# A change to a kernel

A Trainium2 kernel in raw Bass. Each change is traced through the code before it is run; then its result is given, and at the end why.

## The inputs

From the reference program:

~~~python
kernel_name = 'mk_adaln_d2_jaxref_r8_933ce2'
~~~

The reference program's inputs, by name, type and shape:

~~~text
L0_attn_hidden_states: float32 [1, 1024, 256]
L0_attn_q_a_w: float32 [192, 256]
L0_attn_q_a_ln_w: float32 [192]
L0_attn_q_b_w: float32 [3072, 192]
L0_attn_kv_a_w: float32 [1088, 256]
L0_attn_kv_a_ln_w: float32 [64]
L0_attn_kv_b_w: float32 [4096, 64]
L0_attn_o_w: float32 [256, 2048]
L0_attn_sp_q_w: float32 [256, 256]
L0_attn_sp_k_w: float32 [256, 256]
L0_attn_sp_v_w: float32 [256, 256]
L0_attn_sp_o_w: float32 [256, 256]
L0_attn_gate_w: float32 [2, 256]
L0_attn_gate_b: float32 [2]
L0_ffn_Wg: float32 [8, 256, 256]
L0_ffn_Wu: float32 [8, 256, 256]
L0_ffn_Wd: float32 [8, 256, 256]
L0_ffn_Wr: float32 [256, 8]
L0_ffn_temperature: float32 [1]
L0_c: float32 [1, 256]
L0_wmod: float32 [256, 1536]
L1_attn_Wq: float32 [256, 256]
L1_attn_bq: float32 [256]
L1_attn_Wk: float32 [256, 256]
L1_attn_bk: float32 [256]
L1_attn_Wv: float32 [256, 256]
L1_attn_bv: float32 [256]
L1_attn_Wo: float32 [256, 256]
L1_attn_bo: float32 [256]
L1_ffn_shared_w1: float32 [2, 256, 176]
L1_ffn_shared_b1: float32 [2, 176]
L1_ffn_shared_w2: float32 [2, 176, 256]
L1_ffn_shared_b2: float32 [2, 256]
L1_ffn_routed_w1: float32 [16, 256, 176]
L1_ffn_routed_b1: float32 [16, 176]
L1_ffn_routed_w2: float32 [16, 176, 256]
L1_ffn_routed_b2: float32 [16, 256]
L1_ffn_centroids: float32 [16, 256]
L1_ffn_bias: float32 [16]
L1_c: float32 [1, 256]
L1_wmod: float32 [256, 1536]
~~~

## The kernel

This version passes the check below. Parts that the changes do not touch are left out, as marked.

~~~python
import math
import numpy as np
import concourse.bass as bass
from concourse import mybir
F32 = mybir.dt.float32
F32R = mybir.dt.float32r
BF16 = mybir.dt.bfloat16
ALU = mybir.AluOpType
ACT = mybir.ActivationFunctionType
AX = mybir.AxisListType.X
T, D, NT = 1024, 256, 8
H = 16
NE0, NE1, NS1, FF1 = 8, 16, 2, 176
NF = 25
NEG = -1e30
SC0 = 192.0 ** -0.5
G_LO = float(np.float32(0.5 - np.log(4.0 / 3.0)))
G_C = float(np.float32(1.0 / np.e))
def pair_half(l, w):
    quad, half = (w // 4, w // 2 % 2) if l == 0 else (w // 2 % 4, w // 8)
    return 2 * quad + w % 2, half
# ... lines 22 to 30 stand in the diff
        count[step[0]] = count.get(step[0], 0) + 1
        number[step] = count[step[0]]
    return number
def max_steps():
    return [(a, j, kh, 512) for a in range(2) for j in range(4) for kh in range(2)]
def attention_order(lag, at_begin, at_step, evac):
    order, due, n, nu, nh, nk = [], [], 0, 16, 2, 2 * NT
    def steps_of(u):
        return [("max", u, *s) for s in max_steps()]
    def run_due():
        for d in [d for d in due if d[0] <= n]:
            due.remove(d)
            order.extend(d[1])
            if d[2]:
                due.extend((n + k, s, False) for k, s in d[2])
    def unit_head(u):
        return [("neg", u)], [("tr", u), ("row", u)]
    neg, row = unit_head(0)
    order += neg + row
    for u in range(nu):
        todo = steps_of(u + 1) if u + 1 < nu else []
        total, given = len(todo), 0
        begin, last_max = 3 * (u % 2), nk - 5
        order += at_begin(u)
        ready = []
        for k in range(nk):
# ... lines 57 to 63 left out
            for _ in range(due_now // 2):
# ... lines 65 to 70 left out
            for _ in range(due_now):
# ... lines 72 to 84 left out
def main_order():
    chunks = []
    out = [(kind, i) for i in range(NT) for kind in ("ctx", "cadd")]
    def at_begin(u):
        if u % 2 == 0 and u // 2 + 1 < 8:
            chunks.extend(("prep", u // 2 + 1, i) if i is not None else None for i in PREP_TIMES)
        return [("keys", 1)] if u == 0 else []
# ... lines 92 to 102 left out
def pattern_order():
    lead = 6
    maxima = [("max", w, j, kh) for w in range(16) for j in range(4) for kh in range(2)]
# ... lines 106 to 108 left out
    def one_max():
        n = 128 - len(maxima)
        order.append(maxima.pop(0))
# ... lines 112 to 115 left out
    for n in range(16 + lead):
# ... lines 117 to 119 left out
        for _ in range(2 if n < 4 else 1):
# ... lines 121 to 123 left out
    for s in range(128):
        u, kt, pr = s // 16, s % 16 // 2, s % 2
        order.append(("st", u, pr, kt))
# ... lines 127 to 131 left out
        if maxima:
            one_max()
            if not maxima:
                order.append(("shift", 15))
        elif first:
            order.append(first.pop(0))
        if product is not None:
            order.append(("product", product, 1))
        if pr == 1:
            behind.append((s + 3, ("pv", u, kt)))
            if kt == 7:
                behind.append((s + 6, ("evac", u)))
        order.extend(b[1] for b in behind if b[0] == s)
    order.extend(b[1] for b in sorted(behind) if b[0] > 127)
    order.extend(first)
    return order
def experts_order():
    order = [("up", x, 0, m) for x in range(2) for m in range(2)] + [("second",)]
    order += [("up", x, 1, m) for x in range(2) for m in range(2)]
    order += [("down", 0, i) for i in range(NT)] + [("mod",)]
    for x in range(2, 8):
        for half in range(2):
            for m in range(2):
                order.append(("up", x, half, m))
                order += [("down", x - 1, 4 * half + 2 * m + i) for i in range(2)]
# ... lines 157 to 163 stand in the diff
        order.append(maxima.pop(0))
        w, n = order[-1][1], len(pair_max(1, order[-1][1]))
        left = sum(m[1] == w for m in maxima)
        if left == 0:
            order.append(("neg", w))
        if left == n - 2 and w:
            order.append(("shift", w - 1))
    for n in range(lead):
        one_max()
        if n % 2 and beside:
            order.append(beside.pop(0))
        done += 1
    for s, (w, pr, kt) in enumerate(steps):
        order.append(("st", w // 2, pr, kt))
        if s == 1:
            order.append(("clear",))
        while maxima and done < lead + s + 1 + min(s, 32) // 4:
            one_max()
# ... lines 182 to 188 stand in the diff
        order.extend(b[1] for b in behind if b[0] == s)
    order.extend(b[1] for b in sorted(behind) if b[0] >= len(steps))
    return order
R0, R1, R2, R3, Q0, Q1 = ("rope", 0), ("rope", 1), ("rope", 2), ("rope", 3), ("lat", 0), ("lat", 1)
PREP = (
    ((R0, "product"),), ((R0, "swap"),), ((R0, "turn"),),
    ((R0, "high"), (Q0, "product")), ((R0, "low"), (Q0, "high")), ((Q0, "low"),),
    ((R1, "product"),), ((R1, "swap"),), ((R1, "turn"),),
    ((R1, "high"), (R2, "product")), ((R2, "swap"), (R1, "low")), ((R2, "turn"),),
    ((R2, "high"), (Q1, "product")), ((Q1, "high"), (R2, "low")), ((Q1, "low"),),
    ((R3, "product"),), ((R3, "swap"),), ((R3, "turn"),), ((R3, "high"),), ((R3, "low"),),
)
FIRST = (R0, R1, R2, Q0, Q1, R3)
def program(nc, a, out):
    def sem(name):
        return nc.alloc_semaphore(name)
    base = [16512]
    def size_of(shape, dt):
        return (int(np.prod(shape[1:])) * (2 if dt == BF16 else 4) + 31) // 32 * 32
    def sb(name, shape, dt, at=None):
        if at is None:
            at = base[0]
            base[0] += size_of(shape, dt)
        return nc.alloc_sbuf_tensor_at(name, list(shape), dt, offset=at)
    class Region:
        def __init__(self, at):
            self.at = at
        def sb(self, name, shape, dt):
            t = nc.alloc_sbuf_tensor_at(name, list(shape), dt, offset=self.at)
            self.at += size_of(shape, dt)
            assert self.at <= 229344, (name, self.at)
            return t
    wide = [nc.alloc_psum_tensor(f"bank{2 * i}", [128, 2, 512], F32) for i in range(2)]
    bank = [wide[i // 2][:, i % 2, :] for i in range(4)] + [nc.alloc_psum_tensor(f"bank{i}", [128, 512], F32)[:] for i in range(4, 8)]
    x = sb("x", [128, NT, D], F32)
    hT = sb("hT", [128, 2, T], F32)
    HTP = base[0]
    hTh = sb("hTh", [128, 2, T], F32R)
    hTl = sb("hTl", [128, 2, T], F32R)
# ... lines 228 to 230 left out
    idb = sb("idb", [128, 128], BF16)
    maskq = sb("maskq", [128, 128], BF16)
    maskk = sb("maskk", [128, 128], BF16)
    dmask = sb("dmask", [11, 4, 128], F32)
    esum4 = sb("esum4", [128, 68], F32)
    nm = sb("nm", [128, 2, 8], F32)
# ... lines 237 to 240 left out
    gab = sb("gab", [128, 4, D], F32)
    HN = base[0]
    hn = sb("hn", [128, 2, D], F32)
# ... lines 244 to 247 left out
    mp = sb("mp", [128, 3, 2, 4, 2], F32)
# ... lines 249 to 253 left out
    PHASE = base[0]
    A = Region(PHASE)
    KV = A.at
    cosT = A.sb("cosT", [128, T], F32)
    sinT = A.sb("sinT", [128, T], F32)
    W0A = A.at
    w0a = A.sb("w0a", [128, 2, 258], F32)
    WSP = A.at
    wsp = A.sb("wsp", [128, 4, 2, 256], F32)
    WKPE = A.at
# ... lines 264 to 269 left out
    MP = Region(A.at)
    L = Region(A.at)
    A.at += 6144
    LNW = A.at
    lnw = A.sb("lnw", [128, 256], F32)
    qmTa = A.sb("qmTa", [128, T], F32)
    qmTb = A.sb("qmTb", [128, T], F32)
    kvT = A.sb("kvT", [128, T], F32)
# ... lines 278 to 280 left out
    pctx = sb("pctx", [128, NT, D], F32, at=HTP)
    raw = sb("raw", [128, NT, 256], F32, at=HTP + 4 * NT * D)
    OTa = [sb(f"OTa{i}", [128, 512], F32, at=HTP + 4 * NT * D + 2048 * i) for i in range(2)]
    S0 = A.at
    PB = Region(S0 + 64 * 1024)
    Pb = [PB.sb(f"Pb{i}", [128, 512], F32) for i in range(9)]
    PBE = PB.at
    vx = PB.sb("vx", [128, NT, 16 * 17], F32)
    qst2 = sb("qstr", [128, 8, T], F32R, at=S0)
    kst2 = sb("kstr", [128, 8, T], F32R, at=S0 + 32 * 1024)
    PJ = Region(S0 + 64 * 1024)
    stg2 = [sb(f"stgr{i}", [128, 2, T], F32R, at=PJ.at + 8 * 1024 * i) for i in range(2)]
    qbn = sb("qbn", [128, 16, 192], F32, at=S0 + 48 * 1024)
    kvbk = sb("kvbk", [128, 16, 64], F32, at=S0 + 60 * 1024)
    owT = sb("owT", [128, 16, 256], F32, at=S0 + 16 * 1024)
    kvbv = sb("kvbv", [128, 16, 64], F32, at=KV)
    C = Region(WKPE)
# ... lines 298 to 306 left out
    mc = [sb("mc0", [128, 4, 128], F32R, at=HN), L.sb("mc1", [128, 4, 128], F32R)]
    Pbp = Pb[:9] + [sb(f"Pb{i}", [128, 512], F32, at=HTP + 12 * 1024 + 2048 * (i - 12)) for i in (12, 13)]
    S2 = Region(S0)
    QKh, QKl = [[None] * 4, [None] * 4], [[None] * 4, [None] * 4]
    for QK, part in ((QKh, "h"), (QKl, "l")):
        for i2 in range(2):
            for n in range(2):
                for i in (2 * i2, 2 * i2 + 1):
                    QK[n][i] = S2.sb(f"qk{n}{part}{i}", [128, T], F32R)
    M0 = Region(WSP)
    t12 = M0.sb("t12", [128, 2, 512], F32)
    Rt = M0.sb("Rt", [128, 512], F32)
    hn1 = sb("hn1", [128, 4, D], F32, at=WSP)
    M1 = Region(W0A)
    mrow = [M1.sb(f"mrow{i}", [128, 512], BF16) for i in range(2)]
    M1 = Region(LNW)
# ... lines 323 to 325 left out
    M2 = Region(PBE - 2048)
    OTm = [M2.sb(f"OTm{i}", [128, 512], F32) for i in range(2)]
    Pbm = Pb[:8] + [M2.sb(f"Pb{i}", [128, 512], F32) for i in range(9, 12)]
    assert M2.at <= PBE + 8 * 1088
    Ps = [MP.sb(f"Ps{i}", [128, 512], F32) for i in range(3)] + [sb("Ps3", [128, 512], F32, at=HN)]
    cT0 = sb("cT0", [128, 4, 2, 128], F32, at=HTP + 12 * 1024)
    cT = sb("cT1", [128, 4, 2, 128], F32, at=S0)
    cTt = sb("cTt1", [128, 4, D], F32, at=S0 + 4096)
    F = Region(PHASE)
    G = Region(S0)
    wraw = G.sb("wraw", [128, 2, 6 * 256], F32)
    wr = G.sb("wr", [128, 2, 8], F32)
    tmpr = G.sb("tmpr", [128, 2], F32)
    G = Region(S0 + 32 * 1024)
    wh = [G.sb("wh0", [128, 6 * 256], F32R)]
    wl = [G.sb("wl0", [128, 6 * 256], F32R)]
    gz = G.sb("gz", [128, 8, 64], F32)
    G = Region(S0 + 16 * 1024)
    wh += [G.sb("wh1", [128, 6 * 256], F32R)]
    wl += [G.sb("wl1", [128, 6 * 256], F32R)]
    sg = G.sb("sg", [128, 2, 512], F32)
    G = Region(S0 + 48 * 1024)
    g64 = G.sb("g64", [128, 3, NT * 64], F32)
    wm1 = G.sb("wm1", [128, 2, 1536], F32)
    scb1 = G.sb("scb1", [128, 2, 128], F32)
    gt1 = G.sb("gt1", [128, 2, 256], F32)
    acc0 = F.sb("acc0", [128, NT, D], F32)
    w1a = F.sb("w1a", [128, 4, 2, 256], F32)
# ... lines 354 to 360 stand in the diff
    assert F.at <= S0
    E = Region(S0 + 16 * 1024)
    cen = E.sb("cen", [128, 2, 16], F32)
    bib = E.sb("bib", [128, 16], F32)
    b1c = E.sb("b1c", [128, NF], F32)
    b2r = E.sb("b2r", [18, 256], F32)
    selt = E.sb("selt", [128, NF * 128], BF16)
    wr1 = E.sb("wr1", [128, 4, 512], F32)
    v1h = [E.sb(f"v1h{i}", [128, 512], F32R) for i in range(4)]
    v1l = [E.sb(f"v1l{i}", [128, 512], F32R) for i in range(4)]
    gc = E.sb("gc", [128, NT, 113], F32)
    g3 = E.sb("g3", [128, T], BF16)
    gT = E.sb("gT", [18, T], F32)
    sgm = E.sb("sgm", [128, 3, 128], F32)
    gb3 = E.sb("gb3", [128, NT, 16], BF16)
    pad = E.sb("pad", [128, 2, NT, 24], F32)
    top = E.sb("top", [128, NT, 8], F32)
    ngt = E.sb("ngt", [128, NT], F32)
    rl = E.sb("rl", [128, 2, 512], F32)
    hg = E.sb("hg", [128, 2, 512], F32)
    h1h = [E.sb(f"h1h{i}", [128, T], F32R) for i in range(2)]
    h1l = [E.sb(f"h1l{i}", [128, T], F32R) for i in range(2)]
    fin = E.sb("fin", [128, 2, 512], F32)
    scratch = [nc.dram_tensor("scratch", (512, 2, T), F32, kind="Internal").ap(),
               nc.dram_tensor("scratch1", (512, 2, T), F32, kind="Internal").ap()]
# ... lines 386 to 443 left out
    def dve_stats(e, n, half):
        hs = slice(4 * half, 4 * half + 4)
# ... lines 446 to 459 left out
    def dve_rs(e, n, half):
        hs = slice(4 * half, 4 * half + 4)
        e.wait_ge(sd_ok, 2 * n + half + 1)
        e.reciprocal(rs[:, hs], sd[:, hs]).then_inc(rs_ok, 1)
    def act_sd(e, n, half):
        hs = slice(4 * half, 4 * half + 4)
# ... lines 466 to 486 left out
    def act_hT(e, n, half):
        layer, s0 = n // 2, 6 * (n % 2)
        cs = slice(half * 512, half * 512 + 512)
        e.wait_ge(ht_mm, 8 * n + 4 * half + 4)
        for k in range(2):
            e.activation(hT[:, k, cs], turn_bank(n, half, k)[:], ACT.Identity, bias=modc[:, layer, s0 + k:s0 + k + 1],
                         scale=modc[:, layer, s0 + 2 + k:s0 + 3 + k]).then_inc(hT_ok, 1)
# ... lines 494 to 496 left out
    def dve_hTl(e, n, half):
        cs = slice(half * 512, half * 512 + 512)
# ... lines 499 to 512 left out
    def pe_project(e, l, blk, half):
# ... lines 514 to 516 left out
        cs = slice(half * 512, half * 512 + 512)
# ... lines 518 to 536 left out
    def act_project2(e, l, blk, half):
        n, m = BLOCKS[blk]
        i, z = 2 * blk + half, blk % 2
        cs = slice(half * 512, half * 512 + 512)
# ... lines 541 to 545 left out
    def dve_project2(e, l, blk, half):
        n, m = BLOCKS[blk]
        i, z = 2 * blk + half, blk % 2
        cs = slice(half * 512, half * 512 + 512)
# ... lines 550 to 561 left out
    def sp_stack2(e, l, g):
# ... lines 563 to 567 left out
        for n, (st, parts) in enumerate(((qst2, (0, 1, 0)), (kst2, (0, 0, 1)))):
            for par in range(2):
                rows = scratch[l][n * 256 + 32 * p0:n * 256 + 32 * p1, :, :].rearrange(
                    "(p a d) c t -> a c d p t", a=2, d=16)
                for row, part in zip((0, 16, 48), parts):
                    row += 64 * par
                    e.dma_start(st[row:row + 16, p0:p1, :].bitcast(F32), rows[par, part]).then_inc(stacked[g], 16)
    def pool_stack2(e, l, hps):
        n = (hps.start, 8 + 2 * hps.start)[l]
        for par in range(2):
            r, top = (slice(64 * par + 32, 64 * par + 32 + rows) for rows in (16, 2))
            for st, value in ((qst2, 1.0 * l), (kst2, 1.0 - l)):
# ... lines 580 to 586 left out
        if l:
            for par in range(2):
                e.dma_start(kst2[64 * par + 34:64 * par + 37, hps, :],
# ... lines 590 to 604 left out
    def value_columns(i):
        return vx[:, i, :].rearrange("p (h c) -> p h c", c=17)[:, :, 0:16]
    def pool_vx_ones(e, l):
        e.memset(vx[:].rearrange("p i (h c) -> p (i h) c", c=17)[:, :, 16:17], 1.0).then_inc(vx_one, 1)
# ... lines 609 to 628 left out
    def act_raw(e):
        for i in range(NT):
# ... lines 631 to 634 left out
            e.activation(junk[:, 0:192], bank[(i + 2) % 4][:, 0:192], ACT.Square, scale=192.0 ** -0.5, accum_out=ss[:, i, 0:1])
            e.activation(junk[:, 192:256], bank[(i + 2) % 4][:, 192:256], ACT.Square, scale=0.125,
# ... lines 637 to 641 left out
    def dve_scales(e, step):
        if step == 0:
# ... lines 644 to 646 left out
            e.tensor_tensor(gw_[:], gw_[:], gsb[:].unsqueeze(1).to_broadcast([128, NT, 2]), ALU.add).then_inc(gat_v, 1)
            e.wait_ge(gat_v, 1)
            e.tensor_reduce(gm_[:], gw_[:], AX, ALU.max).then_inc(gat_v, 1)
            e.wait_ge(gat_v, 2)
            e.tensor_tensor(gw_[:], gw_[:], gm_[:].unsqueeze(2).to_broadcast([128, NT, 2]),
# ... lines 652 to 655 left out
        else:
            e.wait_ge(gat_s, 1)
            e.tensor_reduce(gm_[:], gw_[:], AX, ALU.add).then_inc(gat_v, 1)
# ... lines 659 to 661 left out
            e.tensor_tensor(gat[:], gw_[:], gm_[:].unsqueeze(2).to_broadcast([128, NT, 2]), ALU.mult).then_inc(gat_v, 1)
    def act_scales(e):
# ... lines 664 to 666 left out
        e.activation(gw_[:], gw_[:], ACT.Exp).then_inc(gat_s, 1)
    def pool_latents(e):
# ... lines 669 to 674 left out
        e.tensor_tensor(kvx[:], raw[:, :, 192:256], rq[:, :, 1:2].to_broadcast([128, NT, 64]), ALU.mult).then_inc(kvx_ok, 1)
        for i in range(NT):
# ... lines 677 to 679 left out
            e.tensor_tensor(qkv[:, z, 0:192], raw[:, i, 0:192], rq[:, i, 0:1].to_broadcast([128, 192]), ALU.mult)
            e.tensor_tensor(qkv[:, z, 192:320].rearrange("p (a c) -> p a c", a=2),
                            raw[:, i, 192:256].unsqueeze(1).to_broadcast([128, 2, 64]),
                            rq[:, i, 1:2].unsqueeze(2).to_broadcast([128, 2, 64]), ALU.mult).then_inc(qkv_ok, 1)
    def pe_latents(e, i):
        z = i % 2
        js = slice(i % 4 * 128, i % 4 * 128 + 128)
# ... lines 687 to 695 left out
    def act_latents(e, half):
        cs = slice(half * 512, half * 512 + 512)
# ... lines 698 to 707 left out
    def pe_fold(e, step):
# ... lines 709 to 727 left out
        else:
            rows, _, h0, c0 = fold_rows(g - 4)
# ... lines 730 to 738 left out
    def act_fold(e, step):
# ... lines 740 to 745 left out
        else:
            rows, dst, h0, _ = fold_rows(g - 4)
            e.activation(dst[0:rows, h0:h0 + 8, :].rearrange("p h c -> p (h c)"), bank[7][0:rows, :],
                         ACT.Copy).then_inc(fold_ok, 1)
    def cols(half):
        return slice(half * 512, half * 512 + 512)
    PATTERN, MAIN, CAUSAL = pattern_order(), main_order(), causal_order()
    NO_M = numbered(MAIN)
    def tile_table(order, banks_at):
        out, had, n = {}, {}, 0
        for s in order:
            if s[0] == "st":
                banks = banks_at(s[1])
                b = banks[n % len(banks)]
                out[s] = (n, b, had.get(b))
                had[b] = n
                n += 1
        return out
    def max_table(order, banks):
        out, had, n = {}, {}, 0
        for s in order:
            if s[0] == "max":
                b = banks[n % len(banks)]
                out[s] = (b, had.get(b))
                had[b] = n
# ... lines 771 to 787 left out
    neg_ok, st_mm, exp_ok, pv_mm, ot_ok = ([sem(f"{n}16"), sem(f"{n}m")] for n in (
        "neg_ok", "st_mm", "exp_ok", "pv_mm", "ot_ok"))
    mx_mm, mp_ok, tr_mm, b6_ok, neg_v, ev_v, clear_ok, mcat_ok = (sem(n) for n in (
        "mx_mm", "mp_ok", "tr_mm", "b6_ok", "neg_v", "ev_v", "clear_ok", "mcat_ok"))
    def dve_neg(e, u, last):
        dst, low = mcat[:, u % 2, :, 3:7], mcat[:, u % 2, :, 7:11]
        e.wait_ge(mp_ok, last)
        e.tensor_reduce(dst, mp[:, u % 3, :, :, :], AX, ALU.max, negate=True).then_inc(neg_v, 1)
        e.wait_ge(neg_v, 2 * u + 1)
        e.tensor_copy(mbf[:], dst).then_inc(neg_v, 1)
        e.wait_ge(neg_v, 2 * u + 2)
        e.tensor_tensor(low, dst, mbf[:], ALU.subtract).then_inc(neg_ok[1], 1)
    def pe_tr(e, u, before):
        e.wait_ge(neg_ok[1], u + 1)
        if before:
            e.wait_ge(b6_ok, before)
        for h in range(2):
            last = e.transpose(bank[6][0:11, 128 * h:128 * h + 128], mcat[:, u % 2, h, :], idf[:])
        last.then_inc(tr_mm, 1)
    def masked_row(e, o, h):
        return e.tensor_tensor(
            o.rearrange("p (j c) -> p j c", j=4),
            bank[6][0:11, 128 * h:128 * h + 128].unsqueeze(1).to_broadcast([11, 4, 128]), dmask[:], ALU.mult)
    rp_mm, rp_sw, rp_cos, rp_sin, rp_sum, rp_hi, rp_lo, lt_mm, lt_hi, lt_lo, key_hi, key_lo = (sem(n) for n in (
# ... lines 812 to 817 stand in the diff
        slot_, turn_ = 1, 0
        if l_ == 0:
            slot_free = [None, None]
            tile_free = {4: (lat_ok, LAT_ALL), 5: (lat_ok, LAT_ALL), 7: (fold_ok, 6)}
        else:
            ring_free = slot_free
            slot_free = [(hT_ok, 12), (hT_ok, 12)]
            tile_free = {4: (pj_low, 16), 5: (pj_low, 16), 7: (pj_low, 16)}
        for s_ in order_:
            if s_[0] in ("max", "evac"):
                slot_ = 1 if s_[0] == "evac" and s_[1] >= 6 and l_ == 0 else 1 - slot_
                RING[l_][s_] = (rings_, slot_, slot_free[slot_])
                rings_ += 1
                slot_free[slot_] = (ring_ok, rings_)
            elif s_[0] == "shift" and s_[1] < 2:
                slot_ = 1 - slot_
                SHIFT[l_][s_[1]] = (2 * slot_, slot_free[slot_])
                slot_free[slot_] = (sh_ok, 16 * l_ + s_[1] + 1)
            elif s_[0] in ("shift", "st"):
                for a_ in range(2 if s_[0] == "st" else 1):
                    b_ = (4, 5, 7)[turn_ % 3]
                    turn_ += 1
                    if s_[0] == "st":
                        TILEP[l_][s_[1:] + (a_,)] = (tiles_, b_, tile_free[b_])
                        tiles_ += 1
                        tile_free[b_] = (exp_ok[0], tiles_)
                    else:
                        SHIFT[l_][s_[1]] = (b_, tile_free[b_])
                        tile_free[b_] = (sh_ok, 16 * l_ + s_[1] + 1)
            elif s_[0] == "product" and s_[2] == 0:
                b_ = (4, 5, 7)[turn_ % 3]
                turn_ += 1
                BANK_P0[s_[1]] = (b_, tile_free[b_])
# ... lines 851 to 858 stand in the diff
        if free is not None:
            e.wait_ge(*free)
        return slot
    def pe_maxp(e, l, s):
# ... lines 863 to 896 stand in the diff
            e.wait_ge(mc_ok, 2 * l + w + 1)
        else:
            e.wait_ge(sh_mm, 16 * l + w - 1)
        e.tensor_copy(m[:, :, :, 32], n).then_inc(nm_ok, 1)
        e.wait_ge(nm_ok, 32 * l + 2 * w + 2)
        e.tensor_tensor(m[:, :, :, 33], n, m[:, :, :, 32].bitcast(F32), ALU.subtract).then_inc(neg_ok[0], 1)
    def pe_shift(e, l, w):
        b, free = SHIFT[l][w]
        e.wait_ge(neg_ok[0], 16 * l + w + 1)
        e.wait_ge(idr_ok, 1)
        e.wait_ge(*free)
        for j in range(4):
            last = e.matmul(bank[b][:, 128 * j:128 * j + 128], mc[w % 2][:, j, :], idr[:], start=True, stop=True)
        last.then_inc(sh_mm, 1)
    def act_shift(e, l, w):
        b, _ = SHIFT[l][w]
        hp, half = pair_half(l, w)
        e.wait_ge(sh_mm, 16 * l + w + 1)
        e.activation(qst2[32:34, hp, cols(half)], bank[b][32:34, :], ACT.Copy)
        e.activation(qst2[96:98, hp, cols(half)], bank[b][96:98, :], ACT.Copy).then_inc(sh_ok, 1)
    def tile_queries(l, half, kt):
        q0 = 512 * half if l == 0 else max(128 * kt, 512 * half)
        return q0, 512 * (half + 1) - q0
    def pe_stp(e, l, s):
# ... lines 921 to 927 stand in the diff
            n, b, free = TILEP[l][u, pr, kt, a]
            e.wait_ge(*free)
# ... lines 930 to 942 stand in the diff
        half = pair_half(l, 2 * u + pr)[1]
        c = tile_queries(l, half, kt)[1]
        for a in range(2):
# ... lines 946 to 976 stand in the diff
        if kt != pair_keys(l, 2 * u) - 1:
            return
        e.wait_ge(pv_mm[0], PVNO[l][u, kt])
        if u >= 2:
            e.wait_ge(ring_mm, RING[l]["evac", u - 2][0] + 1)
        elif l == 0:
            e.wait_ge(qkv_ok, NT)
        e.activation(OTa[u % 2][:], bank[6][:], ACT.Copy).then_inc(ot_ok[0], 1)
    def pe_evacp(e, l, u):
        e.wait_ge(ot_ok[0], 8 * l + u + 1)
        slot = pe_ring(e, l, ("evac", u))
        for j in range(4):
            last = e.matmul(wide[slot][:, 0, 68 * j:68 * j + 68], OTa[u % 2][:, 128 * j:128 * j + 128], esum4[:],
                            start=True, stop=True)
        last.then_inc(ring_mm, 1)
    def dve_evacp(e, l, u):
        hp, half = pair_half(l, 2 * u)
        r, slot, _ = RING[l]["evac", u]
        v = wide[slot][:, 0, 0:272].rearrange("p (j a c) -> p j a c", j=4, a=4)
        d = rcp4[:, u % 2, :].rearrange("p (j a) -> p j a", j=4)
        js = slice(4 * half, 4 * half + 4)
        e.wait_ge(ring_mm, r + 1)
        e.reciprocal(d, v[:, :, :, 16]).then_inc(ev_v, 1)
        if l == 0:
            e.wait_ge(ev_v, 2 * u + 1)
            e.wait_ge(gat_v, 6)
            e.tensor_tensor(d, d, gat[:, js, 1:2].to_broadcast([128, 4, 4]), ALU.mult).then_inc(ev_v, 1)
        e.wait_ge(ev_v, 2 * u + 2 if l == 0 else 16 + u + 1)
        out_ = (pctx, octx)[l][:, js, 32 * hp:32 * hp + 64].rearrange("p j (a c) -> p j a c", a=4)
        e.tensor_tensor(out_, v[:, :, :, 0:16], d.unsqueeze(3).to_broadcast([128, 4, 4, 16]), ALU.mult).then_inc(ring_ok, 1)
# ... lines 1007 to 1020 left out
    def pe_keys_free(e, p):
        if p == 0:
            e.wait_ge(st_mm[0], 128)
        elif p == 1:
            e.wait_ge(st_mm[0], 256)
        else:
            e.wait_ge(st_mm[1], 32 * (p - 1))
    def act_keys(e, pair):
        pe_keys_free(e, pair)
        e.wait_ge(key_hi, 2 * pair)
        for i in (2 * pair, 2 * pair + 1):
            r = slice(0, 64) if i % 2 == 0 else slice(64, 128)
            e.activation(QKh[1][i][r, :], kvT[r, :], ACT.Copy).then_inc(key_hi, 1)
    def dve_keys(e, pair):
        e.wait_ge(key_hi, 2 * pair + 2)
        e.wait_ge(key_lo, 2 * pair)
        for i in (2 * pair, 2 * pair + 1):
            r = slice(0, 64) if i % 2 == 0 else slice(64, 128)
# ... lines 1039 to 1051 left out
    def pe_prep(e, p, i):
        for part, what in PREP[i]:
# ... lines 1054 to 1058 left out
            elif p == 1:
                e.wait_ge(exp_ok[0], 256)
# ... lines 1061 to 1073 left out
    def act_first(e, k):
        part = FIRST[k]
        e.wait_ge(rp_mm if part[0] == "rope" else lt_mm, part[1] + 1)
        if k:
            had = FIRST[k - 1]
            if had[0] == "rope":
                e.wait_ge(rp_cos, had[1] + 1)
                e.wait_ge(d_sw, 64 * (had[1] + 1))
            else:
                e.wait_ge(lt_lo, had[1] + 1)
# ... lines 1084 to 1093 left out
    def pool_first(e, k):
# ... lines 1095 to 1113 left out
        for i, top in enumerate(tops):
            rows = slice(64 * top, 64 * top + 64)
# ... lines 1116 to 1120 left out
        for i, top in enumerate(tops):
            rows = slice(64 * top, 64 * top + 64)
# ... lines 1123 to 1132 left out
    def pool_keys(e):
        pe_keys_free(e, 0)
        e.wait_ge(lat_ok, LAT_ALL)
        for i in range(2):
            r = slice(64 * i, 64 * i + 64)
# ... lines 1138 to 1140 left out
        for i in range(2):
            r = slice(64 * i, 64 * i + 64)
# ... lines 1143 to 1206 left out
    TILEM = tile_table(MAIN, lambda u: (2, 3))
    TILE_ATM = {v[0]: s for s, v in TILEM.items()}
# ... lines 1209 to 1211 left out
    MAXM = max_table([("max", 0, *s) for s in max_steps()] + [s for s in MAIN if s[0] == "max"], (0, 1))
    MAXNO = {s: n + 1 for n, s in enumerate(MAXM)}
    LASTM = {s[1]: n for s, n in MAXNO.items()}
    NPBM = 11
    sums = {}
    for s_ in MAIN:
        if s_[0] == "st" and s_[3] > 0:
            sums[s_] = len(sums) + 1
# ... lines 1220 to 1236 left out
    def pe_maxm(e, s):
        _, u, hd, j, kh, c = s
        b, before = MAXM[s]
        p = u // 2
        if (hd, j, kh) == (0, 0, 0):
# ... lines 1242 to 1245 left out
        qh, _, kh_, _ = tiles_of(2 * p + hd)
        qi = 4 * (u % 2) + j
        e.matmul(bank[b][:, 0:c], qh[:, qi * 128:(qi + 1) * 128], kh_[:, kh * 512:kh * 512 + c],
                 start=True, stop=True).then_inc(mx_mm, 1)
    def dve_maxm(e, s):
        _, u, hd, j, kh, c = s
        b, _ = MAXM[s]
        e.wait_ge(mx_mm, MAXNO[s])
        e.tensor_reduce(mp[:, u % 3, hd, j, kh:kh + 1], bank[b][:, 0:c], AX, ALU.max).then_inc(mp_ok, 1)
    def dve_rowm(e, u):
# ... lines 1256 to 1258 left out
        else:
            e.wait_ge(st_mm[1], 16 * (u - 1))
        masked_row(e, mrow[u % 2 * 2][0:11, :], 0)
        masked_row(e, mrow[u % 2 * 2 + 1][0:11, :], 1).then_inc(b6_ok, 1)
    def pe_stm(e, s):
        _, u, hd, kt = s
        n, b, before = TILEM[s]
        half, p = u % 2, u // 2
# ... lines 1267 to 1273 left out
        e.wait_ge(*((exp_ok[1], before + 1) if before is not None else ring_free[1]))
        qh, ql, kh, kl = tiles_of(2 * p + hd)
        ks, qs, o = slice(kt * 128, kt * 128 + 128), cols(half), bank[b][:]
        e.matmul(o, kh[:, ks], qh[:, qs], start=True, stop=False)
        e.matmul(o, kh[:, ks], ql[:, qs], start=False, stop=False)
        e.matmul(o, kl[:, ks], qh[:, qs], start=False, stop=False)
        e.matmul(o, onesr[:], mrow[u % 2 * 2 + hd][:], start=False, stop=True).then_inc(st_mm[1], 1)
    def act_expm(e, s):
        n, b, _ = TILEM[s]
        e.wait_ge(st_mm[1], n + 1)
        if n >= NPBM:
            had = TILE_ATM[n - NPBM]
            e.wait_ge(pv_mm[1], PVM[had[1], had[2:]])
            e.wait_ge(sum_ok, sum_of(had))
        else:
            e.wait_ge(pv_mm[0], 64)
        e.activation(Pbm[n % NPBM][:], bank[b][:], ACT.Exp, scale=SC0).then_inc(exp_ok[1], 1)
    def pool_sum(e, s):
        _, u, hd, kt = s
# ... lines 1293 to 1296 left out
        e.wait_ge(exp_ok[1], n + 1)
# ... lines 1298 to 1305 left out
    def pe_pvm(e, s):
        _, u, ready = s
        half = u % 2
        b = 4 + half
        if ready[0] == (0, 0):
            if u >= 2:
                e.wait_ge(b6_ok, B6M["project", u - 2, 1] + 1)
            else:
                e.wait_ge(exp_ok[0], 256)
        e.wait_ge(exp_ok[1], TILEM["st", u, *ready[-1]][0] + 1)
        for hd, kt in ready:
            n = TILEM["st", u, hd, kt][0]
            last = e.matmul(bank[b][64 * hd:64 * hd + 64, :], kvx[:, kt, :], Pbm[n % NPBM][:],
                            start=(kt < 1), stop=(kt == NT - 1), skip_group_check=True)
        last.then_inc(pv_mm[1], 1)
    def act_otm(e, s):
        _, u, ready = s
        half = u % 2
# ... lines 1324 to 1340 left out
    def dve_recip(e, u):
# ... lines 1342 to 1348 left out
        e.tensor_tensor(r, r, gat[:, 4 * (u % 2):4 * (u % 2) + 4, 0:1].to_broadcast([128, 4, 2]), ALU.mult).then_inc(rec_ok, 1)
    def pe_project_out(e, s):
        _, u, q = s
# ... lines 1352 to 1355 left out
        for k in range(2):
            j = 2 * q + k
            for hd, b in ((0, 6), (1, 4 + u % 2)):
                r = slice(64 * hd, 64 * hd + 64)
# ... lines 1360 to 1362 left out
    def dve_add_out(e, s):
        _, u, q = s
# ... lines 1365 to 1378 left out
    def pool_scale(e):
# ... lines 1380 to 1382 left out
        e.tensor_tensor(mo[:], mo[:], gab[:, 0, :].unsqueeze(1).to_broadcast([128, 8, 256]), ALU.mult).then_inc(sc_ok, 1)
        e.wait_ge(d_wv, 16)
        w = wsp[:, 3, :, :]
        e.tensor_tensor(w, w, gab[:, 0, :].unsqueeze(1).to_broadcast([128, 2, 256]), ALU.mult).then_inc(sc_ok, 1)
        e.wait_ge(sc_ok, 2)
    def pe_ctx(e, i):
        e.wait_ge(b6_ok, B6M["ctx", i])
        if i == 0:
            e.wait_ge(ring_ok, RING[0]["evac", 7][0] + 1)
# ... lines 1392 to 1411 left out
    CAUSAL_DONE = (ring_ok, RING0[1] + len(RING[1]))
    def pe_out_projection(e):
        e.wait_ge(*CAUSAL_DONE)
        for i in range(NT + 2):
            if i < NT:
# ... lines 1417 to 1419 left out
                for k in range(2):
                    last = e.transpose(bank[z][:, k * 128:(k + 1) * 128], octx[:, i, k * 128:(k + 1) * 128], idf[:])
# ... lines 1422 to 1470 left out
    def bc(v):
        return v.unsqueeze(2).to_broadcast([128, NT, 8])
# ... lines 1473 to 1508 left out
    def act_gating0_a(e):
        e.wait_ge(g0, 1)
        e.activation(Z[0], Z[0], ACT.Exp).then_inc(g0, 1)
        e.wait_ge(g0, 9)
        e.activation(Z[3], Z[1], ACT.Exp, scale=-1.0 / 0.1).then_inc(g0, 1)
    def act_gating0_b(e):
        e.activation(Z[4], Z[1], ACT.Exp, scale=-1.0 / 0.3).then_inc(g0, 1)
    def dve_gating0_b(e):
        def pairs(dst, i, op):
            v = V[4][:, i, :]
            return e.tensor_tensor(dst[:, i, :, :], v.unsqueeze(1).to_broadcast([128, 8, 8]),
                                   v.unsqueeze(2).to_broadcast([128, 8, 8]), op)
# ... lines 1521 to 1523 left out
        e.tensor_reduce(small[0], V[2], AX, ALU.add).then_inc(g0, 1)
# ... lines 1525 to 1539 left out
        e.tensor_reduce(Z[5], big.rearrange("p i j k -> p (i j) k"), AX, ALU.add).then_inc(g0, 1)
        e.wait_ge(g0, 19)
        e.scalar_tensor_tensor(out=Z[4], in0=Z[5], scalar=2.0, in1=Z[4], op0=ALU.is_lt, op1=ALU.mult).then_inc(g0, 1)
    def dve_gating0_c(e):
        e.wait_ge(g0, 20)
        e.tensor_reduce(small[1], V[4], AX, ALU.add).then_inc(g0, 1)
# ... lines 1546 to 1559 left out
        e.tensor_reduce(small[2], V[2], AX, ALU.add).then_inc(g0, 1)
# ... lines 1561 to 1594 left out
    def pe_up0(e, x_, half, m):
# ... lines 1596 to 1606 left out
        for g in range(2):
            for k in range(2):
                ws = slice((2 * g + k) * 256 + m * 128, (2 * g + k) * 256 + m * 128 + 128)
# ... lines 1610 to 1635 left out
    def pe_down0(e, x_, i):
        z, n = x_ % 2, 8 * x_ + i
        b = 4 + i % 4
        ts = slice(i * 128, (i + 1) * 128)
# ... lines 1640 to 1652 left out
        for k in range(2):
            ws = slice((4 + k) * 256, (5 + k) * 256)
# ... lines 1655 to 1758 left out
    t4 = top[:, :, 3:4].to_broadcast([128, NT, 16])
# ... lines 1760 to 1769 left out
    def act_gating1(e):
        e.wait_ge(lg1_mm, 1)
        e.activation(sgf[0], bank[6][:, 0:128], ACT.Exp, scale=-1.0).then_inc(g1, 1)
    def dve_gating1(e):
        def after(n):
            e.wait_ge(g1, n)
        wide = [128, NT, 16]
# ... lines 1777 to 1782 left out
        e.tensor_tensor(sgv[0], sgv[0], bib[:].unsqueeze(1).to_broadcast(wide), ALU.add).then_inc(g1, 1)
# ... lines 1784 to 1792 left out
        e.tensor_reduce(ngt[:], sgv[1], AX, ALU.add).then_inc(g1, 1)
# ... lines 1794 to 1802 left out
        e.tensor_tensor(padded[1][:, :, 8:24], padded[0][:, :, 7:23],
                        ngt[:].unsqueeze(2).to_broadcast(wide), ALU.add).then_inc(g1, 1)
# ... lines 1805 to 1812 left out
        e.tensor_reduce(sd[:], sgv[0], AX, ALU.add).then_inc(g1, 1)
# ... lines 1814 to 1819 left out
        e.tensor_tensor(gc[:, :, 0:16], sgv[0], sd[:].unsqueeze(2).to_broadcast(wide), ALU.mult).then_inc(g1, 1)
# ... lines 1821 to 1834 left out
    def pe_begin_sums(e):
# ... lines 1836 to 1838 left out
        for i in range(NT):
            ts = slice(i * 128, (i + 1) * 128)
            for k in range(2):
                for part in (hTh, hTl):
                    e.matmul(sum_bank(i)[:, k * 128:(k + 1) * 128], part[:, k, ts], idr[:],
                             start=(i % 2 == 0 and k == 0 and part is hTh), stop=False, skip_group_check=True)
    def pe_gate_rows(e):
        for half in range(2):
# ... lines 1847 to 1853 left out
        for half in range(2):
# ... lines 1855 to 1859 left out
    def pe_bias_sums(e):
        e.wait_ge(gT_ok, 2)
        for i in range(NT):
            e.matmul(sum_bank(i), gT[:, i * 128:(i + 1) * 128], b2r[:], start=False, stop=False, skip_group_check=True)
# ... lines 1864 to 1878 left out
    def pe_up1(e, f, half):
# ... lines 1880 to 1885 left out
        for k in range(2):
            ws = slice(k * 128, (k + 1) * 128)
# ... lines 1888 to 1922 left out
    def pe_down1(e, f, half):
        z, y, n = f % 4, f % 2, 2 * f + half
        e.wait_ge(h1l_ok, n + 1)
        for i in range(4 * half, 4 * half + 4):
            ts = slice(i * 128, (i + 1) * 128)
            last = three(e, sum_bank(i), h1h[y][:, ts], h1l[y][:, ts], v1h[z][:, 256:512], v1l[z][:, 256:512], False,
                         f == NF - 1, skip_group_check=True)
# ... lines 1930 to 1944 left out
        for f, half in ready:
# ... lines 1946 to 1960 left out
    def dve_finish(e):
        for j in range(4):
            g = gab[:, 3, :].unsqueeze(1).to_broadcast([128, 2, 256])
# ... lines 1964 to 1981 left out
        for half in range(2):
# ... lines 1983 to 2049 left out
        for half in range(2):
# ... lines 2051 to 2071 left out
        for half in range(2):
# ... lines 2073 to 2076 left out
    def vector(e):
        dve_spread(e, 0)
        for half in range(2):
            dve_stats(e, 0, half)
            dve_rs(e, 0, half)
        for half in range(2):
# ... lines 2083 to 2108 left out
        for s in MAIN:
# ... lines 2110 to 2123 left out
                dve_add_out(e, s)
            elif s[0] == "cadd":
                dve_cadd(e, s[1])
            elif s == ("norm", 0):
                dve_split_up(e, 0)
                dve_stats(e, 1, 0)
            elif s == ("norm", 1):
                dve_rs(e, 1, 0)
                dve_hn(e, 1, 0)
            elif s[0] == "keys":
                dve_keys(e, s[1])
            elif s[0] == "prep":
                dve_prep(e, s[1], s[2])
        e.wait_ge(*MAIN_DONE)
        dve_experts0(e)
        dve_stats(e, 2, 0)
        dve_rs(e, 2, 0)
        dve_hn(e, 2, 0)
        dve_stats(e, 2, 1)
        dve_rs(e, 2, 1)
        dve_hn(e, 2, 1)
        for blk in range(2):
            for half in range(2):
                dve_project2(e, 1, blk, half)
        for i in range(NT):
# ... lines 2149 to 2154 stand in the diff
            elif s[0] == "neg":
                dve_negp(e, 1, s[1])
            elif s[0] == "project":
                dve_project2(e, 1, s[1], s[2])
            elif s[0] == "evac":
                dve_evacp(e, 1, s[1])
            elif s[0] == "clear":
                dve_clearp(e, 1)
        dve_out_projection(e)
        e.memset(gc[:], 1.0).then_inc(filled, 1)
        e.memset(pad[:], 0.0).then_inc(filled, 1)
        dve_stats(e, 3, 0)
        dve_rs(e, 3, 0)
        dve_hn(e, 3, 0)
        dve_stats(e, 3, 1)
        dve_rs(e, 3, 1)
        dve_hTl(e, 3, 0)
        dve_hn(e, 3, 1)
        e.memset(g3[:], 0.0).then_inc(filled, 1)
        dve_hTl(e, 3, 1)
        dve_gating1(e)
        for f in range(NF):
            for half in range(2):
                dve_gated1(e, f, half)
        dve_finish(e)
    def scalar(e):
# ... lines 2181 to 2184 left out
        for half in range(2):
# ... lines 2186 to 2189 left out
        for half in range(2):
# ... lines 2191 to 2213 left out
        for s in MAIN:
# ... lines 2215 to 2218 left out
            elif s[0] == "keys":
# ... lines 2220 to 2233 left out
        for half in range(2):
# ... lines 2235 to 2251 left out
        for half in range(2):
            act_hT(e, 3, half)
        act_experts1(e)
    def gpsimd(e):
        pool_rest(e)
        pool_stack2(e, 0, slice(0, 4))
# ... lines 2258 to 2265 left out
        pool_stack2(e, 0, slice(4, 8))
# ... lines 2267 to 2278 left out
        pool_stack2(e, 1, slice(0, 4))
        pool_stack2(e, 1, slice(4, 8))
# ... lines 2281 to 2283 left out
    def sync(e):
# ... lines 2285 to 2300 left out
        for d, n in ((idb, "idb"), (maskq, "maskq"), (maskk, "maskk"), (dmask, "dmask"), (tri, "tri"),
# ... lines 2302 to 2318 left out
        e.wait_ge(st_mm[1], 16 * 14)
# ... lines 2320 to 2359 left out
def constants():
# ... lines 2361 to 2363 left out
    c["idb"] = bits(eye)
    q, k = np.arange(128)[:, None], np.arange(128)[None, :]
    c["maskq"] = bits(np.where(k > q, NEG, 0.0))
    c["maskk"] = np.ascontiguousarray(c["maskq"].T)
# ... lines 2368 to 2381 left out
    fr = np.outer(np.arange(T, dtype=np.float32), inv.astype(np.float32)).astype(np.float32)
    cos, sin = np.cos(fr).T.astype(np.float32), np.sin(fr).T.astype(np.float32)
# ... lines 2384 to 2387 left out
    al = (slopes[:, None] * (np.arange(T, dtype=np.float32) - np.float32(T - 1))[None, :]) * np.float32(4)
    c["krow"] = np.zeros((2, 3, 8, T), np.float32)
    r = al.astype(np.float32)
    for i in range(3):
        part = value_of(bits(r))
        c["krow"][:, i] = part.reshape(8, 2, T).transpose(1, 0, 2)
# ... lines 2394 to 2404 left out
def layout(i):
# ... lines 2406 to 2413 left out
    d["w0a"] = rows2(cat(i["L0_attn_q_a_w"], kva[:64], i["L0_attn_gate_w"]).T)
    d["q_ln"], d["kv_ln"], d["gate_b"] = i["L0_attn_q_a_ln_w"], i["L0_attn_kv_a_ln_w"], i["L0_attn_gate_b"]
    kpe = kva[64:].reshape(8, 2, 64, 256)[:, ::-1].reshape(1024, 256).T
# ... lines 2417 to 2425 left out
    d["wsp0"] = np.ascontiguousarray(np.stack(
        [rows2(i[f"L0_attn_sp_{n}_w"].T) for n in "qkvo"], 1))
# ... lines 2428 to 2433 left out
    d["bqk"] = np.ascontiguousarray(np.concatenate(
        [i["L1_attn_bq"].reshape(2, 128).T, i["L1_attn_bk"].reshape(2, 128).T], 1))
    d["bv"], d["bo"] = i["L1_attn_bv"], i["L1_attn_bo"]
    d["cen"] = rows2(i["L1_ffn_centroids"].T)
# ... lines 2438 to 2445 left out
    d["b1c"] = np.ascontiguousarray(cat(b1, np.zeros(pad, b1.dtype)).reshape(NF, 128).T)
    d["b2r"] = np.ascontiguousarray(cat(i["L1_ffn_routed_b2"], i["L1_ffn_shared_b2"]))
    return d
def kernel(**inputs):
# ... lines 2450 to 2457 left out
    o = nc.dram_tensor("out_x", (1, T, D), F32, kind="ExternalOutput").ap()
# ... lines 2459 to 2461 left out
~~~

## The check

Each version is built for the chip and then run in the instruction-level simulator with its race detector on. The run must end, and the outputs must be finite and agree with the reference within bounds. A version can fail by a data race, a semaphore race, a deadlock, NaN or inf, wrong values, a read of memory that it has not written, or a refusal by the build. The simulator fills memory that was never written with NaN and refuses most reads of bytes that still belong to an earlier tile.

## Change 1, to the kernel above

~~~diff
--- before.py
+++ after.py
@@ -22,9 +22,9 @@
 def pair_keys(l, w):
     return NT if l == 0 else 4 * pair_half(l, w)[1] + 4
 def pair_max(l, w):
-    half = pair_half(l, w)[1]
-    return [(j, kh, min(512, keys - 512 * kh)) for j in range(4) for keys in (T if l == 0 else (4 * half + j + 1) * 128,)
-            for kh in range(2) if keys > 512 * kh]
+    if l == 0:
+        return [(j, kh) for j in range(4) for kh in range(2)]
+    return [(0, 0)] + [(j, 1) for j in range(1, 4)] + [(j, 2) for j in range(4) if pair_half(1, w)[1]]
 def numbered(order):
     count, number = {}, {}
     for step in order:
@@ -157,7 +157,7 @@
     return order + [("down", 7, i) for i in range(NT)]
 def causal_order():
     lead, steps = 14, [(2 * u, pr, kt) for u in range(8) for kt in range(pair_keys(1, 2 * u)) for pr in range(2)]
-    maxima = [("max", w, j, kh) for w in range(16) for j, kh, _ in pair_max(1, w)]
+    maxima = [("max", w, j, kh) for w in range(16) for j, kh in pair_max(1, w)]
     beside = [("project", b, h) for b in (2, 3) for h in range(2)]
     order, behind, done = [], [], 0
     def one_max():
@@ -182,7 +182,7 @@
             done += 1
             if not maxima:
                 order.append(("shift", 15))
-        if pr == 1:
+        if pr == 1 and kt % 2:
             behind.append((s + 3, ("pv", w // 2, kt)))
             if kt == pair_keys(1, w) - 1:
                 behind.append((s + 6, ("evac", w // 2)))
@@ -354,7 +354,11 @@
     bcol = F.sb("bcol", [128, 4], F32)
     bvb = F.sb("bvb", [128, 256], F32)
     bob = F.sb("bob", [128, 256], F32)
-    octx = sb("octx", [128, NT, D], F32, at=F.at)
+    J = Region(F.at)
+    octx = J.sb("octx", [128, NT, D], F32)
+    mp1 = J.sb("mp1", [128, 3, 2, 4, 3], F32)
+    Pbc = Pb[:9] + [J.sb(f"Pbc{i}", [128, 512], F32) for i in range(9)]
+    assert J.at <= S0
     hf = F.sb("hf", [128, 2, 512], F32)
     hh = [F.sb(f"hh{i}", [128, 2, T], F32R) for i in range(2)]
     hl = [F.sb(f"hl{i}", [128, 2, T], F32R) for i in range(2)]
@@ -812,6 +816,7 @@
         "rp_mm", "rp_sw", "rp_cos", "rp_sin", "rp_sum", "rp_hi", "rp_lo", "lt_mm", "lt_hi", "lt_lo", "key_hi", "key_lo"))
     ring_mm, ring_ok, sh_mm, sh_ok, nm_ok, mc_ok, pc_ok, d_sw, half_ok = (sem(n) for n in (
         "ring_mm", "ring_ok", "sh_mm", "sh_ok", "nm_ok", "mc_ok", "pc_ok", "d_sw", "half_ok"))
+    mp1_ok = sem("mp1_ok")
     RING, TILEP, SHIFT, PVNO, BANK_P0 = [{}, {}], [{}, {}], [{}, {}], [{}, {}], {}
     tiles_, rings_, pvs_ = 0, 0, 0
     for l_, order_ in enumerate((PATTERN, CAUSAL)):
@@ -851,8 +856,9 @@
                 tile_free[b_] = (pc_ok, s_[1] + 1)
             elif s_[0] == "pv":
                 pvs_ += 1
-                PVNO[l_][s_[1:]] = pvs_
-    NPBP = 11
+                for kt_ in ((s_[2],), (s_[2] - 1, s_[2]))[l_]:
+                    PVNO[l_][s_[1], kt_] = pvs_
+    PBR = (Pbp, Pbc)
     TILE0, RING0 = (0, len(TILEP[0])), (0, len(RING[0]))
     def pe_ring(e, l, s):
         _, slot, free = RING[l][s]
@@ -863,34 +869,45 @@
         _, w, j, kh = s
         hp, half = pair_half(l, w)
         qi = 4 * half + j
-        c = dict((m[:2], m[2]) for m in pair_max(l, w))[j, kh]
-        masked = l == 1 and kh == half
         if (j, kh) == (0, 0):
             e.wait_ge(stacked[min(hp // 2, 2)], STACKED * (l + 1))
             e.wait_ge(ones2, (4 if hp < 4 else 8) if l == 0 else 8 + (8 if hp < 4 else 16))
             if l:
                 e.wait_ge(bias_ok[hp // 4], 32)
         slot = pe_ring(e, l, s)
-        for a in range(2):
-            r = slice(64 * a, 64 * a + 64)
-            last = e.matmul(wide[slot][:, a, 0:c], qst2[r, hp, qi * 128:qi * 128 + 128],
-                            kst2[r, hp, kh * 512:kh * 512 + c], start=True, stop=True)
-        if masked:
+        if l == 0:
+            parts = [(0, qi, 512 * kh, 512)]
+        elif kh == 0:
+            parts = [(128 * i, 4 * half + i, 512 * half + 128 * i, 128) for i in range(4)]
+        else:
+            parts = [(0, qi, 512 * half, 128 * j)] if kh == 1 else [(0, qi, 0, 512)]
+        for o, q, k0, c in parts:
             for a in range(2):
-                last = e.matmul(wide[slot][:, a, c - 128:c], idb[:], maskq[:], start=False, stop=True,
+                r = slice(64 * a, 64 * a + 64)
+                last = e.matmul(wide[slot][:, a, o:o + c], qst2[r, hp, q * 128:q * 128 + 128], kst2[r, hp, k0:k0 + c],
+                                start=True, stop=True)
+        if len(parts) > 1:
+            for a in range(2):
+                last = e.matmul(wide[slot][:, a, :].rearrange("p (j c) -> p j c", j=4), idb[:],
+                                maskq[:].unsqueeze(1).to_broadcast([128, 4, 128]), start=False, stop=True,
                                 skip_group_check=True)
         last.then_inc(ring_mm, 1)
     def dve_maxp(e, l, s):
         _, w, j, kh = s
-        c = dict((m[:2], m[2]) for m in pair_max(l, w))[j, kh]
         r, slot, _ = RING[l][s]
         e.wait_ge(ring_mm, r + 1)
-        e.tensor_reduce(mp[:, w % 3, :, j, kh], wide[slot][:, :, 0:c], AX, ALU.max).then_inc(ring_ok, 1)
+        if l == 0:
+            last = e.tensor_reduce(mp[:, w % 3, :, j, kh], wide[slot][:], AX, ALU.max)
+        elif kh == 0:
+            last = e.tensor_reduce(mp1[:, w % 3, :, :, 0], wide[slot][:].rearrange("p a (j c) -> p a j c", j=4), AX, ALU.max)
+        else:
+            last = e.tensor_reduce(mp1[:, w % 3, :, j, kh], wide[slot][:, :, 0:128 * j if kh == 1 else 512], AX, ALU.max)
+        last.then_inc(ring_ok, 1)
     def dve_negp(e, l, w):
         n, m = nm[:, w % 2, :].rearrange("p (a j) -> p j a", a=2), mc[w % 2][:].rearrange("p j (a c) -> p j a c", a=2)
-        j, kh, _ = pair_max(l, w)[-1]
+        j, kh = pair_max(l, w)[-1]
         e.wait_ge(ring_ok, RING[l]["max", w, j, kh][0] + 1)
-        e.tensor_reduce(nm[:, w % 2, :].rearrange("p (a j) -> p a j", a=2), mp[:, w % 3, :, :, 0:kh + 1], AX, ALU.max,
+        e.tensor_reduce(nm[:, w % 2, :].rearrange("p (a j) -> p a j", a=2), (mp, mp1)[l][:, w % 3, :, :, 0:kh + 1], AX, ALU.max,
                         negate=True).then_inc(nm_ok, 1)
         e.wait_ge(nm_ok, 32 * l + 2 * w + 1)
         if w < 2:
@@ -921,7 +938,7 @@
         _, u, pr, kt = s
         hp, half = pair_half(l, 2 * u + pr)
         q0, c = tile_queries(l, half, kt)
-        masked = l == 1 and kt >= 4 * half
+        on_diagonal = l == 1 and kt >= 4 * half
         if kt == 0:
             e.wait_ge(sh_ok, 16 * l + 2 * u + pr + 1)
         for a in range(2):
@@ -930,13 +947,11 @@
             r = slice(64 * a, 64 * a + 64)
             last = e.matmul(bank[b][:, 0:c], kst2[r, hp, kt * 128:kt * 128 + 128], qst2[r, hp, q0:q0 + c],
                             start=True, stop=True)
-            if not masked:
+            if not on_diagonal:
                 last.then_inc(st_mm[0], 1)
-        if masked:
-            for a in range(2):
-                b = TILEP[l][u, pr, kt, a][1]
-                e.matmul(bank[b][:, 0:128], idb[:], maskk[:], start=False, stop=True,
-                         skip_group_check=True).then_inc(st_mm[0], 1)
+        for a in range(2 if on_diagonal else 0):
+            b = TILEP[l][u, pr, kt, a][1]
+            e.matmul(bank[b][:, 0:128], idb[:], maskk[:], start=False, stop=True, skip_group_check=True).then_inc(st_mm[0], 1)
     TILE_ATP = {v[0]: (l_, s_) for l_ in range(2) for s_, v in TILEP[l_].items()}
     def act_expp(e, l, s):
         _, u, pr, kt = s
@@ -946,31 +961,35 @@
             n, b, _ = TILEP[l][s[1:] + (a,)]
             i = n - TILE0[l]
             e.wait_ge(st_mm[0], n + 1)
-            if i >= NPBP:
-                had = TILE_ATP[n - NPBP][1]
+            if i >= len(PBR[l]):
+                had = TILE_ATP[n - len(PBR[l])][1]
                 e.wait_ge(pv_mm[0], PVNO[l][had[0], had[2]])
             elif i in (0, 4):
                 e.wait_ge(so[i // 4], 32 * l + 32)
             elif i == 9 and l == 0:
                 e.wait_ge(qkv_ok, NT)
-            e.activation(Pbp[i % NPBP][:, 0:c], bank[b][:, 0:c], ACT.Exp, scale=0.25).then_inc(exp_ok[0], 1)
+            e.activation(PBR[l][i % len(PBR[l])][:, 0:c], bank[b][:, 0:c], ACT.Exp, scale=0.25).then_inc(exp_ok[0], 1)
     def pe_pvp(e, l, s):
         _, u, kt = s
         half = pair_half(l, 2 * u)[1]
-        q0, c = tile_queries(l, half, kt)
-        if kt == 0:
+        kts = ((kt,), (kt - 1, kt))[l]
+        if kts[0] == 0:
             if u:
                 e.wait_ge(ot_ok[0], 8 * l + u)
             else:
                 e.wait_ge(clear_ok, l + 1)
                 e.wait_ge(vx_one, 2 * l + 1)
                 e.wait_ge(v_ok, 8 * l + NT)
-        e.wait_ge(exp_ok[0], TILEP[l][u, 1, kt, 1][0] + 1)
-        for a in range(4):
-            hp = pair_half(l, 2 * u + a // 2)[0]
-            h, i = 2 * hp + a % 2, TILEP[l][u, a // 2, kt, a % 2][0] - TILE0[l]
-            last = e.matmul(bank[6][32 * a:32 * a + 17, 512 - c:512], vx[:, kt, h * 17:h * 17 + 17], Pbp[i % NPBP][:, 0:c],
-                            start=(kt == 0), stop=(kt == pair_keys(l, 2 * u) - 1), skip_group_check=True)
+        n = TILEP[l][u, 1, kt, 1][0]
+        e.wait_ge(exp_ok[0], n + 1)
+        for t in kts:
+            c = tile_queries(l, half, t)[1]
+            for a in range(4):
+                hp = pair_half(l, 2 * u + a // 2)[0]
+                h, i = 2 * hp + a % 2, TILEP[l][u, a // 2, t, a % 2][0] - TILE0[l]
+                last = e.matmul(bank[6][32 * a:32 * a + 17, 512 - c:512], vx[:, t, h * 17:h * 17 + 17],
+                                PBR[l][i % len(PBR[l])][:, 0:c],
+                                start=(t == 0), stop=(t == pair_keys(l, 2 * u) - 1), skip_group_check=True)
         last.then_inc(pv_mm[0], 1)
     def act_otp(e, l, s):
         _, u, kt = s
@@ -2149,6 +2168,8 @@
             e.wait_ge(v_mm, 8 + i + 1)
             e.tensor_tensor(value_columns(i), head_columns(bank[6 + i % 2][:, 0:256]), head_columns(bvb[:]),
                             ALU.add).then_inc(v_ok, 1)
+        e.memset(mp1[:], NEG).then_inc(mp1_ok, 1)
+        e.wait_ge(mp1_ok, 1)
         for s in CAUSAL:
             if s[0] == "max":
                 dve_maxp(e, 1, s)
~~~

### Trace

**1. Hunks, in order.**
- `pair_max`: layer 1 becomes `(0,0)`, `(1..3,1)` and, for half 1, `(0..3,2)`.
- `causal_order`: it unpacks pairs, and `pv` is ordered only for odd `kt`.
- SBUF: `mp1` and nine `Pbc` tiles are placed behind `octx`.
- New semaphore `mp1_ok`. `PVNO` of layer 1 gets two keys per `pv`. `PBR` replaces `NPBP`.
- `pe_maxp`: four diagonal blocks share one bank per `a`, then one mask matmul covers the bank.
- `dve_maxp` and `dve_negp`: they use `mp1`.
- `pe_stp`: a rename and a folded loop.
- `act_expp` and `pe_pvp`: 18 buffers in layer 1, and two key tiles per `pv`.
- `vector`: a memset of `mp1` and a wait.

**2. Counts of maxima.** Before, half 0 had one entry per j (keys at most 512), so 4, and half 1 had 8. Now they are 1+3 = 4 and 1+3+4 = 8. `n`, `left == n - 2`, `lead` and the ring numbering therefore keep their values. The last entry is `(3,1)` for w<8 and `(3,2)` for w≥8, which is what `dve_negp` looks up in `RING`.

**3. Space.** `octx` takes 8192 bytes, `mp1` 72·4 = 288, `Pbc` 9·2048 = 18432, together 26912 past `F.at`. On the other path `hf` (4096), `hh` (2·8192) and `hl` (2·8192) take 36864 past the same address, under `assert F.at <= S0`. So `J.at` stays below `S0`.

**4. Do `mp1` and `Pbc` overwrite live expert data?** They lie over part of `hh` and part of `hl`. The memset comes after `e.wait_ge(v_mm, 8 + i + 1)` on the Vector queue. That PE work uses layer 1's normalised input, which follows `dve_experts0` and the statistics. The first `Pbc` write waits on `st_mm[0]` of a causal tile, later still on PE. Those readers are finished by then.

**5. Is `mp1` wholly written before it is read?** `e.memset(mp1[:], NEG)` is followed by `e.wait_ge(mp1_ok, 1)`. Column 1 of j = 0 keeps NEG, which is harmless in a max. For w=0, `dve_negp` reads `0:2`; for w=8 it reads `0:3`, whose third column was just written for all four j. The wait on the last `ring_ok` covers earlier reductions of the same queue.

**6. Could the pair products deadlock with 18 tiles?** Each step makes two tiles. A `pv` queued at step s+3 covers steps s-3..s, so the oldest is consumed at most six steps after it was made. Tile n needs the `pv` of tile n-18, nine steps back: for tile 18 (step 9) that is tile 0, in the `pv` of s=3, placed at step 6. `PVNO` has both kt keys, and key counts 4 and 8 end on odd kt 3 and 7, so the evacuation and `stop` are still reached. In `pe_pvp` the wait is for the last of the eight tiles; their exps were counted in order. Closed.

**7. Operands of the mask matmul.** The output is `[128,4,128]` in one bank, 512 columns. The moving operand is bf16 with a repeated dimension, in SBUF. The width is within one bank. The source bytes are `maskq`, loaded as before.

**8. Do the four diagonal blocks survive until the mask is added?** For `(0,0)`, `parts` is `(0,4h,512h,128)`, `(128,...)`, `(256,...)`, `(384,...)`. Each is issued with `start=True, stop=True` into `wide[slot][:, a, o:o + c]`, all in the same bank and across all 128 partitions. The Trainium skill's PSUM page states that a `first_mm` matmul clears the written bits of the whole 2 KiB bank on the quadrants it writes, leaving the data, and that a matmul without it overwrites where the bit is clear.
 - After o=0: columns 0..127 are set.
 - After o=128: the bank is cleared, and only 128..255 are set.
 - After o=256: only 256..383 are set.
 - After o=384: only 384..511 are set.

 The mask then runs with `start=False` over 0..511. Columns 384..511 get score plus mask. Columns 0..383 are overwritten by the mask alone: 0 where k ≤ q, NEG where k > q. `skip_group_check=True` leaves no group check on it. The scores of blocks j = 0, 1, 2 are lost. In the old code one `start` covered all `c` columns, so the mask accumulated; `pe_begin_sums` likewise starts once per bank.

**9. Does a wrong maximum matter?** It is only a softmax shift, and the ones column of `vx` divides it out, so a moderate error would cancel. The question is its size. For j = 0..2 the diagonal maximum becomes exactly 0, so the shift is max(0, other blocks). Layer 1's scores carry `al = slopes * (k - (T-1)) * 4`, and the exp uses `scale=0.25`, so the exponent holds slope·(k−1023). The slopes line is left out. Their use in a distance bias, carried in three bf16 parts, fits the usual sixteen positive slopes, the steepest near 0.7. For query 0 the only key has bias about −720; for queries near 600 the nearest key is still about −300.

**10. Consequence.** The true maximum would be near those negative values and would cancel them. With 0 as the maximum, `act_expp` computes exp of about −720 plus a small product, which underflows to 0 in fp32. Every visible key of that row and head underflows, so column 16 in `dve_evacp` is 0. `e.reciprocal(d, v[:, :, :, 16])` then gives inf, and the following multiply with a zero numerator gives NaN in `octx`. `pe_stp` itself still masks properly: it starts each bank once before adding `maskk`, so nothing there restores the lost shift.

**11. Races around the changed reads.** `dve_maxp` waits for `ring_mm`, incremented by the last mask matmul, and PE matmuls complete in order. `ring_ok` is raised by the single reduction. No unordered bank access appears.

**12. Weighing.** Space, order, ring depth and initialisation close. The certain fault is the repeated `start=True` in one bank before an accumulating mask. It produces no error of its own; its first sign should be the inf from reciprocals of zero sums for steep-slope heads, then NaN in the output. Were the unseen slopes small, the shift would cancel and the result might survive, which is less likely.

Verdict before the run: it produces NaN or inf (chance of passing: 6 in 100).

### Result

The version produced NaN or inf.

~~~text
NonfiniteError: rcp4_62 has 24576 nonfinite elements, 75%
~~~

## Trying a fix

Step 8 found it, and steps 9 and 10 its effect. The 24576 elements equal 128·3·4·16: `rcp4` as `dve_evacp` broadcasts it to `[128, 4, 4, 16]`, infinite for j = 0, 1, 2 of four, the three blocks whose scores later starts expose, hence 75%.

~~~diff
--- before.py
+++ after.py
@@ -886,5 +886,5 @@
                 r = slice(64 * a, 64 * a + 64)
                 last = e.matmul(wide[slot][:, a, o:o + c], qst2[r, hp, q * 128:q * 128 + 128], kst2[r, hp, k0:k0 + c],
-                                start=True, stop=True)
+                                start=(o == 0), stop=True, skip_group_check=(o > 0))
         if len(parts) > 1:
             for a in range(2):
~~~

Each `a` has its own bank, and o = 0 now clears it once. The blocks at 128, 256 and 384 find clear bits, overwrite and set them, so the mask adds to all 512 columns. Single-part maxima still start at o = 0. The group-check flag follows the idiom of `pe_begin_sums`. No wait, count or space total moves. The remaining risk is a fault behind the first in the 18-buffer ring or the space behind `octx`. Chance of passing: 90 in 100.

The patched version passed the check.

The pass confirms that one clearing start per `a` bank keeps the diagonal scores, and that no second fault the check can see lay behind it; the patched version was not run on a chip. It cures the fault and gives up none of the change. That the nonfinite values are infinite and belong to j = 0, 1, 2 is inferred, partly from the left-out slopes line: the message gives only a count and a share. `pe_shift` and `pe_evacp` also start repeatedly in one bank, but nothing is accumulated onto their blocks afterwards, so neither needs mending.

## Why change 1 failed

The PSUM page gives the rule: a starting matmul clears the written bits of its whole bank on the quadrants it writes, and a later matmul without the flag adds only where the bit is set. Before the change, one starting matmul per bank covered all `c` columns, so every column that the mask touched had its bit set. By the page's trn2 measurements a chip would lose the scores too (not run).

The trace in hindsight. The forecast was right. Step 8 decided it. The recount agrees: 8192 + 288 + 18432 = 26912 bytes, against 36864 for `hf`, `hh` and `hl`; tile 18 falls at step 9, and the `pv` that frees tile 0 at step 6. Steps 9 and 10 rested on the left-out slopes line, as steps 9 and 12 say. The message settles that doubt: `rcp4` was nonfinite, so the lost shift did not cancel. The NaN in `octx` that step 10 expects is not shown, since the message stops at `rcp4`, whose count fits its broadcast read in the multiply after the reciprocal. The pass of the patched version bears out steps 3 to 6, within what the check can see.

To carry over. When one matmul per PSUM bank is split into several column blocks followed by an accumulating matmul, trace the written bits after each block: every further `start=True` in that bank and quadrant makes the accumulation overwrite the earlier blocks.
